# A change to a kernel

A Trainium2 kernel in raw Bass. Each change is traced through the code before it is run; then its result is given, and at the end why.

## The inputs

From the reference program:

~~~python
kernel_name = 'mk_perceiver_d2_seqx_r4_1e10bf'
~~~

The reference program's inputs, by name, type and shape:

~~~text
x: float32 [8, 64, 256]
ctx_1024: float32 [8, 1601, 256]
L0_xattn_Wq: float32 [256, 256]
L0_xattn_Wk: float32 [256, 256]
L0_xattn_Wv: float32 [256, 256]
L0_xattn_Wo: float32 [256, 256]
L0_attn_Wq: float32 [256, 256]
L0_attn_Wk: float32 [256, 256]
L0_attn_Wv: float32 [256, 256]
L0_attn_Wo: float32 [256, 256]
L0_attn_bo: float32 [256]
L0_ffn_Wg: float32 [256, 256]
L0_ffn_bg: float32 [256]
L0_ffn_We: float32 [8, 256, 256]
L0_ffn_be: float32 [8, 256]
L1_xattn_Wq: float32 [256, 256]
L1_xattn_bq: float32 [256]
L1_xattn_Wk: float32 [256, 256]
L1_xattn_bk: float32 [256]
L1_xattn_Wv: float32 [256, 256]
L1_xattn_bv: float32 [256]
L1_xattn_Wo: float32 [256, 256]
L1_xattn_bo: float32 [256]
L1_attn_A: float32 [64, 64]
L1_attn_B: float32 [64, 256]
L1_attn_C: float32 [256, 64]
L1_attn_gamma: float32 [256]
L1_attn_beta: float32 [256]
L1_ffn_router_gate: float32 [8, 256]
L1_ffn_w_gate: float32 [8, 1024, 256]
L1_ffn_router_up: float32 [8, 256]
L1_ffn_w_up: float32 [8, 1024, 256]
L1_ffn_router_down: float32 [8, 1024]
L1_ffn_w_down: float32 [8, 256, 1024]
~~~

## The kernel

This version passes the check below. Parts that the changes do not touch are left out, as marked.

~~~python
from contextlib import ExitStack
import concourse.bass as bass
import numpy as np
from concourse import mybir
F32 = mybir.dt.float32
F16 = mybir.dt.float16
U32 = mybir.dt.uint32
ALU = mybir.AluOpType
ACT = mybir.ActivationFunctionType
AX = mybir.AxisListType
P = 128
D = 256
KC = D // P
B = 8
G = 2 * B
NQ = 64
T = B * NQ
TT = T // P
H = 16
DH = D // H
NP = H // 2
S = 1601
KT = -(-S // P)
HALF = (S + 1) // 2
E = 8
# ... lines 26 to 28 left out
BANK = 512
SIDE = 64
SQUARE = 32
PARTS = 4
VW = DH + 1
GROUPS = H // 4
W_SCALE = 256.0
M_SCALE = 64.0
# ... lines 37 to 43 left out
V_TILES = [range(2 * v, min(2 * v + 2, KT)) for v in range((KT + 1) // 2)]
K_UNITS, V_UNITS = 8, len(V_TILES)
# ... lines 46 to 85 left out
X = [(0, e, 0, 2) for e in range(E)] + [(0, e, 2, 3) for e in range(E)] + [(1, e, 0, 2) for e in range(2)] + \
# ... lines 87 to 111 left out
def events(g, k):
    at = KT * g + k
# ... lines 114 to 122 left out
    for t in range(TT):
        found += [(name, int(name[0] == "q"), t) for name in MID.get(at - KT * (2 * t + 2) - MID_START, [])]
    for t in range(TT - 1):
        ticks = SSM if t < 2 else SSM_THIRD
        found += [(name, 1, t) for name in ticks.get(at - KT * (B + 2 * t + 2) - MID_START, [])]
# ... lines 128 to 133 left out
def scores_first(units):
    at = units.index("S")
    if at and units[at - 1][0] in "KNV":
        return units[:at - 1] + ["S", units[at - 1]] + units[at + 1:]
# ... lines 138 to 140 left out
def has_unit(name, g):
    return name in ("S", "W") or 0 <= round_of(name, g) < G
# ... lines 143 to 146 left out
            "m": 18 + 3 * t}[name[0]]
def place(name, prologue):
    if name[0] in "KNV":
        return int(name[1:]) % 2 if prologue else int(name in SECOND_BANK)
    return 3 if prologue and name[0] == "P" and int(name[1:]) % 2 else 2
# ... lines 152 to 159 stand in the diff
    if name[:2] == "f_" and name[2:].isdigit():
        return "f_r", 8 * t + 2 * int(name[2:]) + 2
    if name[:2] == "s_" and name[2:].isdigit():
        return "scan", 7 * t + int(name[2:]) + 2
    return {"out": ("x_added", TT * layer + t + 1), "a_v": ("a_v", t + 1), "a_qk": ("a_qk", t + 1),
            "a_e": ("a_exp", t + 1), "a_w": ("a_wT", t + 1), "a_z": ("a_z", t + 1), "a_x": ("a_added", t + 1),
            "f_gate": ("f_m", t + 1), "q_make": ("q32_done", TT * layer + t + 1), "s_u": ("scan", 7 * t + 1),
            "s_y": ("gelu", t + 1), "r_logits": ("lgm_in", t + 1), "power": ("am_pow", t + 1)}.get(name)
# ... lines 168 to 174 stand in the diff
        last[at] = read_by(name, r)
    before["q_turn", 0, 0], before["q_make", 0, 0] = None, event_read_by("q_turn", 0, 0)
# ... lines 177 to 183 stand in the diff
                last[at] = read_by(name, r)
            for event in events(g, k):
                if event_read_by(*event):
                    before[event] = last[3]
                    last[3] = event_read_by(*event)
# ... lines 189 to 194 left out
def pairs_and_quarter(i):
    return NP // 2 * (i // NP) + i % 2, i % NP // 2
# ... lines 197 to 202 left out
def build(nc, d, out):
    with ExitStack() as ctx:
        def sb(stack, name, shape, dt=F32):
            return stack.enter_context(nc.sbuf_tensor(name, shape, dt))
        sems = {}
        def sem(name):
            if name not in sems:
                sems[name] = ctx.enter_context(nc.semaphore(name))
            return sems[name]
        def need(eng, name, value):
            if value > 0:
                eng.wait_ge(sem(name), value)
# ... lines 215 to 219 left out
        for i in range(2):
            wkh.append(sb(ctx, f"wkh{i}", [P, KC, D], F16))
            wkl.append(sb(ctx, f"wkl{i}", [P, KC, D], F16))
            wvh.append(sb(ctx, f"wvh{i}", [P, KC, D], F16))
            wvl.append(sb(ctx, f"wvl{i}", [P, KC, D], F16))
# ... lines 225 to 231 stand in the diff
        half = sb(ctx, "half", [P, 1])
        table = sb(ctx, "table", [P, 1])
        bT = sb(ctx, "bT", [P, KC, N])
        cT = sb(ctx, "cT", [N, D])
        rw = sb(ctx, "rw", [P, KC, 2, E])
# ... lines 237 to 245 left out
        SM_IOTA, SM_MIX, SM_HEAD = 2, 10, 18
        with ExitStack() as s:
            am = sb(s, "am", [N, 6, 2, N])
        fb = sb(ctx, "fb", [P, E * D], F16)
        ones16 = sb(ctx, "ones16", [P, P], F16)
        fb32 = sb(ctx, "fb32", [P, E * D // P])
        fbp = sb(ctx, "fbp", [P, 2, E * D // P], F16)
        xn = sb(ctx, "xn", [P, D])
        xnT = sb(ctx, "xnT", [P, KC, P])
        xh = sb(ctx, "xh", [P, KC, P], F16)
        xl = sb(ctx, "xl", [P, KC, P], F16)
# ... lines 257 to 301 left out
        with ExitStack() as s:
            xch.append(sb(s, "xch0", [P, E, KC, T], F16))
            xcl.append(sb(s, "xcl0", [P, E, KC, T], F16))
        aw = sb(ctx, "aw", [P, 4, KC, D])
        wg = sb(ctx, "wg", [P, KC, D])
        fwh = sb(ctx, "fwh", [P, KC, E * D], F16)
        fwl = sb(ctx, "fwl", [P, KC, E * D], F16)
# ... lines 309 to 311 left out
        ks = [sb(ctx, "ks0", [P, NP, S], F16)]
        with ExitStack() as s:
            xch.append(sb(s, "xch1", [P, E, KC, T], F16))
            xcl.append(sb(s, "xcl1", [P, E, KC, T], F16))
            wh = sb(s, "wh", [P, W_RING, KC * E * P], F16)
            wl = sb(s, "wl", [P, W_RING, KC * E * P], F16)
        ks.append(sb(ctx, "ks1", [P, NP, S], F16))
        ch, cl = [sb(ctx, "ch0", [P, KC, S], F16)], [sb(ctx, "cl0", [P, KC, S], F16)]
        kh = sb(ctx, "kh", [P, 2, S], F16)
        kl = sb(ctx, "kl", [P, 2, S], F16)
        k32 = sb(ctx, "k32", [P, 2, QW])
        ch.append(sb(ctx, "ch1", [P, KC, S], F16))
        cl.append(sb(ctx, "cl1", [P, KC, S], F16))
        with ExitStack() as s:
            ih = sb(s, "ih", [P, IT, T], F16)
            il = sb(s, "il", [P, IT, T], F16)
            i32 = sb(s, "i32", [P, 2, T])
            sg = sb(s, "sg", [P, 3, T])
            ldT = sb(s, "ldT", [E, T])
        c32 = [c32a[:, 0, :], c32a[:, 1, :], c32b[:, 0, :], c32b[:, 1, :]]
        v = sb(ctx, "v", [P, KT, H, VW])
        p32 = sb(ctx, "p32", [P, PRING, H * NQ])
        qcur = [sb(ctx, f"qcur{i}", [P, NP, NQ], F16) for i in range(2)]
# ... lines 335 to 341 stand in the diff
        ps = ctx.enter_context(nc.psum_tensor("ps", [P, 8, BANK], F32))
        flat = ps[:, :, :].rearrange("p b c -> p (b c)")
        slot = [flat[:, 2048:2560], flat[:, 2560:3072], flat[:, 3072:4096], flat[:, 1024:2048]]
        mid = ps[:, 3, :]
        pvb = ps[:, 2, 0:GROUPS * NQ].rearrange("p (g q) -> p g q", g=GROUPS)
# ... lines 347 to 350 left out
        def scaled_by_act(i):
            return X_BOTH <= i < len(X) and i % 2 == 1
# ... lines 353 to 363 left out
        def heads_by_dim(q):
            return q.rearrange("p (a c) -> p c a", a=H).unsqueeze(3).broadcast_to([P, DH, H, 4])
        @block.sync
        def _(sp):
            def load(dst, src, name):
                sp.dma_start(dst, src).then_inc(sem(name), 16)
            def load_ctx(n):
# ... lines 371 to 373 left out
                load(c32[ctx_slot(n)][:, 0:w], d["ctxT"][b, :, kc, k0:k0 + w], f"ctx_in{ctx_slot(n)}")
            def load_stage(z):
                if z == STAGE_JOBS - 1:
                    return
                need(sp, "stage_lo", 1 if z == 1 else z - 1 if z > 2 else 0)
# ... lines 379 to 382 left out
                load(stage[stage_at(z)][:, :], src, f"stage_in{stage_at(z)}")
            def store_expert_bias():
                sp.wait_ge(sem("stage_lo"), STAGE_JOBS)
                for n in range(2):
                    load(d["fbparts"][n].rearrange("(p c) -> p c", p=P), fbp[:, n, :], "fb_out")
                sp.wait_ge(sem("fb_out"), 32)
                sp.wait_ge(sem("fb_clear"), 1)
                for n in range(2):
                    load(fb[64 + 32 * n:65 + 32 * n, :], d["fbparts"][n:n + 1, :], "fb_in")
            def restack(r, mt):
                sp.wait_ge(sem("klo_done"), K_UNITS * r + 4 * mt + 4)
                need(sp, "main_mm", 2 * KT * (r - 1) if r > 1 else 0)
                for j in range(4):
                    for n, part in enumerate((kh, kl, kh)):
                        load(ks[r % 2][n + 1:P:PARTS, 4 * mt + j, :], part[32 * j:32 * j + 32, mt, :], f"stacked{mt}")
            def load_queries(r):
                layer, b = r // B, r % B
                sp.wait_ge(sem("q_out"), 48 * (TT * layer + b // 2 + 1))
                need(sp, "main_mm", 2 * KT * (r - 1) if r > 1 else 0)
                if r == 0:
                    sp.wait_ge(sem("qcur_zero"), 1)
                for n, part in enumerate((0, 0, 1)):
                    heads = d["qscratch"][layer, part, :, NQ * b:NQ * b + NQ]
                    load(qcur[r % 2][n + 1:P:PARTS, :, :], heads.rearrange("(j i) q -> i j q", j=NP), "qcur_in")
            def load_high_queries(r):
                layer, b = r // B, r % B
                sp.wait_ge(sem("q_out"), 48 * (TT * layer + b // 2 + 1))
                need(sp, "p_mm", 2 * NP * (r - 1) if r > 1 else 0)
                load(qbcur[r % 2][:, :, :, :], d["qbscratch"][layer, :, b, :, :, :], f"qbcur_in{r % 2}")
            def store_queries(layer, t):
                sp.wait_ge(sem("ql_done"), TT * layer + t + 1)
                sp.wait_ge(sem("qb_ready"), TT * layer + t + 1)
                for part, q in enumerate((qh, ql)):
                    load(d["qscratch"][layer, part, :, P * t:P * t + P].rearrange("(m p) q -> p m q", m=2), q[:, :, :],
                         "q_out")
                load(d["qbscratch"][layer, :, 2 * t:2 * t + 2, :, :, :],
                     qb[:, :, :, :, :, :].rearrange("p b m w h q -> p b m w (h q)"), "q_out")
            def store_parts(b):
                sp.wait_ge(sem("clo_done"), 4 * b + 4)
                for part, c in enumerate((ch, cl)):
                    load(d["cparts"][b, part], c[b % 2][:, :, :], f"parts_stored{b % 2}")
            def load_parts(r, h):
# ... lines 425 to 427 left out
                sp.wait_ge(sem("v_mm"), V_UNITS * (r - 2) + (4 if h == 0 else V_UNITS))
                need(sp, f"parts_in{h}", 32 * b)
                for part, c in enumerate((ch, cl)):
                    load(c[u][:, :, k0:k0 + w], d["cparts"][b, part, :, :, k0:k0 + w], f"parts_in{h}")
            def event(name, layer, t):
                if name == "q_store":
                    store_queries(layer, t)
                elif name == "a_v":
                    sp.wait_ge(sem("a_v"), t + 1)
                    for n in range(2):
                        load(d["scratch"][2 * t + n].rearrange("h s c -> s h c"),
                             a_v[NQ * n:NQ * n + NQ, :].rearrange("s (h c) -> s h c", h=H), "scratch_out")
# ... lines 440 to 461 left out
            for g in range(G):
                for k in range(KT):
# ... lines 464 to 497 left out
                    if (g, k) == (G - 1, 1):
                        sp.wait_ge(sem("main_mm"), 2 * KT * (G - 1))
# ... lines 500 to 509 left out
        def _(pool):
            def load(dst, src, name):
                pool.dma_start(dst, src).then_inc(sem(name), 16)
            def inverse_root(i):
                pool.wait_ge(sem("var_ready"), i + 1)
                nc.gpsimd.tensor_tensor(rstd[:, :], ve[:, :], half[:, :], ALU.pow).then_inc(sem("rstd_ready"), 1)
# ... lines 516 to 520 left out
            def scale_tokens(i):
                r, e, t0, t1 = X[i]
                if i == 0:
                    pool.wait_ge(sem("k_mm"), K_UNITS * B)
                    pool.wait_ge(sem("v_mm"), V_UNITS * B)
                pool.wait_ge(sem("cmb_done"), t1)
                need(pool, "xcT_mm", i - 1)
                for t in range(t0, t1):
                    ins = nc.gpsimd.tensor_scalar(xg[:, i % 2, t - t0, :], xm[:, t, :], cmb[:, TT * r + t, e:e + 1], None,
                                                  ALU.mult)
                ins.then_inc(sem(f"xg_ready{i % 2}"), 1)
            def event(name, layer, t):
# ... lines 533 to 535 left out
                elif name == "x":
                    if t + 2 < len(X) and t + 2 not in (X_THIRD, X_THIRD + 1) and not scaled_by_act(t + 2):
# ... lines 538 to 544 left out
            nc.gpsimd.memset(half[:, :], -0.5).then_inc(sem("half_ready"), 1)
            nc.gpsimd.memset(qcur[0][:, :, :], 0.0)
            nc.gpsimd.memset(qcur[1][:, :, :], 0.0).then_inc(sem("qcur_zero"), 1)
            load(small[:, :], d["small"], "const_in")
            load(bias[:, :, :], d["bias"], "const_in")
            load(rows[:, :, :], d["rows"][:, 0:4, :], "const_in")
# ... lines 551 to 556 stand in the diff
            load(rdw[:, :, :], d["rdw"], "rw_in")
            pool.wait_ge(sem("half_ready"), 1)
            inverse_root(0)
            nc.gpsimd.memset(v[:, :, :, DH:VW], 1.0).then_inc(sem("v_ones"), 1)
            for ku in range(8):
# ... lines 562 to 564 left out
            for g in range(G):
                for k in range(KT):
                    for name in STEP_UNITS[k]:
                        if name[0] in "KN" and has_unit(name, g):
# ... lines 569 to 581 left out
        def _(pe):
            def mm(o, lhsT, rhs, start, stop, shared=False):
                return nc.tensor.matmul(o, lhsT, rhs, start=start, stop=stop, skip_group_check=shared)
# ... lines 585 to 593 left out
            def k_unit(r, ku, o):
# ... lines 595 to 598 left out
                for kc in range(KC):
                    for n, (a, c) in enumerate(((wkh, ch), (wkh, cl), (wkl, ch))):
                        last = mm(o[:, 0:w], a[layer][:, kc, mt * P:mt * P + P], c[u][:, kc, k0:k0 + w],
                                  kc == 0 and n == 0, kc == KC - 1 and n == 2)
                last.then_inc(sem("k_mm"), 1)
            def v_unit(r, vu, o):
                layer, u = r // B, r % 2
                input_ready(r, int(P * (V_TILES[vu][-1] + 1) > HALF))
                for i, kt in enumerate(V_TILES[vu]):
                    n = TILE_ROWS[kt]
                    for kc in range(KC):
                        for m, (c, w) in enumerate(((ch, wvh), (ch, wvl), (cl, wvh))):
                            last = mm(o[0:n, D * i:D * i + D], c[u][:, kc, P * kt:P * kt + n], w[layer][:, kc, :],
                                      kc == 0 and m == 0, kc == KC - 1 and m == 2)
                last.then_inc(sem("v_mm"), 1)
            def p_unit(r, i, o):
# ... lines 615 to 619 left out
                elif i == 0:
                    pe.wait_ge(sem(f"qbcur_in{r % 2}"), 16 * ((r + 1) // 2))
                pe.wait_ge(sem("khi_done"), K_UNITS * r + 4 * mt + quarter + 1)
                for n in range(2):
                    rr = slice(SIDE * n, SIDE * n + SIDE)
# ... lines 625 to 649 stand in the diff
                    if g < 2:
                        pe.wait_ge(sem(f"ones_in{g}"), 16)
                    pe.wait_ge(sem("qcur_in"), 16 * 3 * (g + 1))
                    pe.wait_ge(sem("row_done"), g + 1)
                    for mt in range(2):
                        pe.wait_ge(sem(f"stacked{mt}"), 16 * 12 * (g + 1))
                need(pe, "exp_done", 2 * KT * g + 2 * k)
                for j in range(NP):
                    for side in range(2):
                        rr = slice(SIDE * side, SIDE * side + SIDE)
                        last = mm(ps[0:n, side, NQ * j:NQ * j + NQ], ks[u][rr, j, P * k:P * k + n], qcur[u][rr, j, :],
                                  True, True)
                        if j == NP - 1:
                            last.then_inc(sem("main_mm"), 1)
            def weigh(g, k):
                n, buf = TILE_ROWS[k], (KT * g + k) % PRING
                if k == 0:
                    need(pe, "oT_done", g)
                if k % 2 == 0:
                    pe.wait_ge(sem("v_done"), V_UNITS * g + k // 2 + 1)
                pe.wait_ge(sem("exp_done"), 2 * KT * g + 2 * k + 2)
                for gr in range(GROUPS):
                    for c in range(4):
                        h = 4 * gr + c
                        at = BANK * (h % 2) + NQ * (h // 2)
                        last = mm(pvb[32 * c:32 * c + VW, gr, :], v[0:n, k, h, :], p32[0:n, buf, at:at + NQ],
                                  k == 0 and gr == 0, k == KT - 1, True)
                last.then_inc(sem("pv_mm"), 1)
            def project(o, lhsT, rhs):
                for kc in range(KC):
                    last = mm(o, lhsT[kc], rhs[kc], kc == 0, kc == KC - 1)
                return last
            def transpose_tokens(i):
                r, e, t0, t1 = X[i]
                if i == 0:
                    pe.wait_ge(sem("max_done"), 2 * NP * G)
                    pe.wait_ge(sem("row_done"), G)
                elif i == X_SECOND:
                    pe.wait_ge(sem("exp_done"), 2 * KT * G)
# ... lines 689 to 695 left out
            def gate_part(n, e, t0, t1):
                if e == 0 and t0 == 0:
                    pe.wait_ge(sem("wlo_done"), n + 1)
                    if n == 0:
                        pe.wait_ge(sem("v_done"), V_UNITS * G)
                if n == 0:
                    pe.wait_ge(sem("xcl_ready"), X.index((0, e, t0, t1)) + 1)
# ... lines 703 to 709 left out
            def event(name, layer, t):
# ... lines 711 to 735 left out
                elif name == "power":
# ... lines 737 to 741 left out
                    mm(mid[0:N, N:2 * N], am[:, t, 0, :], am[:, t, 1, :], True, True).then_inc(sem("am_mm"), 1)
# ... lines 743 to 755 left out
                elif name == "a_w":
# ... lines 757 to 760 left out
                    nc.tensor.transpose(mid[:, D:D + P], a_mT[:, :], ident[:, :]).then_inc(sem("a_w_mm"), 1)
# ... lines 762 to 764 left out
                elif name == "a_x":
                    mm(mid[:, D:2 * D], a_m[:, :], a_z[:, :], True, True).then_inc(sem("a_x_mm"), 1)
# ... lines 767 to 769 left out
                elif name[:2] == "f_":
# ... lines 771 to 777 left out
                    mm(mid[:, :], ones16[64:97, :], fb[64:97, c], True, False)
                    for kc in range(KC):
                        for n, (a, w) in enumerate(((xh, fwh), (xh, fwl), (xl, fwh))):
                            last = mm(mid[:, :], a[:, kc, :], w[:, kc, c], False, kc == KC - 1 and n == 2)
# ... lines 782 to 785 left out
                elif name == "s_y":
                    mm(mid[:, 0:D], st_s[:, :, :].rearrange("n b q -> n (b q)"), cT[:, :], True,
                       True).then_inc(sem("y_mm"), 1)
                elif name[:2] == "s_":
                    i = int(name[2:])
                    mm(mid[0:N, 0:2 * (NQ - (1 << i))], am[:, i, 1, :], st_s[:, :, 0:NQ - (1 << i)], True,
                       True).then_inc(sem("scan_mm"), 1)
                elif name == "r_logits":
                    pe.wait_ge(sem("rw_in"), 32)
                    project(mid[:, 0:2 * E], xT, [rw[:, kc, :, :].rearrange("p r e -> p (r e)") for kc in range(KC)])\
                        .then_inc(sem("r_mm"), 1)
            pe.wait_ge(sem("ident_in"), 16)
            for name in PROLOGUE_UNITS:
# ... lines 799 to 812 stand in the diff
                        elif name == "W" and k > 1:
                            for kt in WEIGH_AT[k]:
                                weigh(g, kt)
                        elif name == "W":
                            for kt in WEIGH_AT[k] if g else ():
# ... lines 818 to 838 left out
            def router_down(it):
                pe.wait_ge(sem("inter"), it + 1)
                last = mm(ps[0:E, 1, :], rdw[:, it, :], i32[:, it % 2, :], it == 0, it == IT - 1)
                last.then_inc(sem("rd_mm"), 1)
            for w in range(GATES, 2 * IT):
# ... lines 844 to 847 left out
                for e in range(E):
                    if w == GATES:
                        pe.wait_ge(sem("xcl_ready"), X.index((1, e, 2, 4)) + 1)
# ... lines 851 to 863 left out
            for e in range(E):
# ... lines 865 to 871 left out
                for t in range(TT):
                    o = down_place(e, t)
                    for it in range(IT):
                        c = slice(D * it, D * it + D)
                        for n, (a, b_) in enumerate(((ih, wh), (ih, wl), (il, wh))):
                            last = mm(o, a[:, it, P * t:P * t + P], b_[:, w % W_RING, c], it == 0 and n == 0,
# ... lines 878 to 883 left out
        def _(act):
            def split_stage(z):
# ... lines 886 to 888 left out
                if z < 2:
                    w = s[:, :].rearrange("p (k w c) -> p k w c", k=KC, w=2)
                    nc.scalar.activation(wkh[z][:, :, :], w[:, :, 0, :], ACT.Copy, scale=W_SCALE)
                    ins = nc.scalar.activation(wvh[z][:, :, :], w[:, :, 1, :], ACT.Copy, scale=W_SCALE)
                elif z < 6:
                    ins = nc.scalar.activation(fwh[:, (z - 2) // 2, 1024 * (z % 2):1024 * (z % 2) + 1024], s[:, :],
                                               ACT.Copy, scale=W_SCALE)
                else:
                    ins = nc.scalar.activation(fbp[:, 0, :], fb32[:, :], ACT.Copy, scale=W_SCALE)
                ins.then_inc(sem("stage_hi"), 1)
            def split_ctx(n):
                g, i, s = n // 4, n % 4, ctx_slot(n)
                h, kc, u = i // 2, i % 2, g % 2
                k0, w = HALVES[h]
                act.wait_ge(sem(f"ctx_in{s}"), 16 * ctx_loads(n))
                need(act, "v_mm", V_UNITS * (g - 2) + (4 if h == 0 else V_UNITS))
                need(act, f"parts_stored{u}", 32 * (g // 2))
# ... lines 906 to 912 stand in the diff
                    need(act, "klo_done", K_UNITS * r + i - 1)
                    need(act, f"stacked{mt}", 16 * 12 * r)
                    how = dict(scale=1 / W_SCALE)
                    func = ACT.Copy
# ... lines 917 to 920 left out
                elif letter == "V" and layer == 0:
                    kts = V_TILES[i]
                    n = TILE_ROWS[kts[0]]
                    act.wait_ge(sem("v_mm"), V_UNITS * r + i + 1)
                    need(act, "pv_mm", KT * (r - 1) + kts[-1] + 1)
# ... lines 926 to 940 stand in the diff
                for side in range(2):
                    act.wait_ge(sem("main_mm"), 2 * step + side + 1)
                    nc.scalar.activation(p32[0:n, step % PRING, BANK * side:BANK * side + BANK], ps[0:n, side, :],
                                         ACT.Exp, scale=DH ** -0.5).then_inc(sem("exp_done"), 1)
            def split_w(w):
                act.wait_ge(sem(f"w_in{w % 3}"), 16 * (w // 3 + 1))
                if w == 0:
                    for mt in range(2):
                        act.wait_ge(sem(f"stacked{mt}"), 16 * 12 * G)
                    act.wait_ge(sem("p_mm"), 2 * NP * G)
                    act.wait_ge(sem("klo_done"), K_UNITS * G)
                    act.wait_ge(sem("v_mm"), V_UNITS * G)
                elif w >= W_RING:
                    unit = w - W_RING
                    act.wait_ge(sem("gu_mm"), min(unit + 1, 2 * IT))
                    need(act, "d_mm", unit + 1 - 2 * IT)
                nc.scalar.activation(wh[:, w % W_RING, :], w32[:, w % 3, :], ACT.Copy, scale=W_SCALE)\
                   .then_inc(sem("whi_done"), 1)
            def split_tokens(i):
                r, e, t0, t1 = X[i]
# ... lines 961 to 964 left out
                if r == 1:
                    act.wait_ge(sem("main_mm"), 2 * KT * G)
                o = ps[:, token_bank(i), :].rearrange("p (k c) -> p k c", k=KC)[:, :, 0:P * (t1 - t0)]
                nc.scalar.activation(xch[r][:, e, :, P * t0:P * t1], o, ACT.Copy).then_inc(sem("xch_ready"), 1)
                if scaled_by_act(i + 2):
                    r, e, t0, t1 = X[i + 2]
                    act.wait_ge(sem("cmb_done"), t1)
                    for t in range(t0, t1):
                        ins = nc.scalar.activation(xg[:, i % 2, t - t0, :], xm[:, t, :], ACT.Copy,
                                                   scale=cmb[:, TT * r + t, e:e + 1])
                    ins.then_inc(sem(f"xg_ready{i % 2}"), 1)
            def event(name, layer, t):
                if name.endswith("_turn"):
# ... lines 978 to 981 left out
                    if name == "f_turn":
                        act.wait_ge(sem("xnT_ready"), m + 1)
                        nc.scalar.activation(xh[:, :, :], xnT[:, :, :], ACT.Copy).then_inc(sem("xh_ready"), 1)
                elif name == "q_make":
# ... lines 986 to 988 left out
                    for mt in range(2):
                        o = mid[:, P * mt:P * mt + P]
                        if layer:
                            ins = nc.scalar.activation(q32[:, mt, :], o, ACT.Identity, bias=bias[:, 0, mt:mt + 1])
                        else:
                            ins = nc.scalar.activation(q32[:, mt, :], o, ACT.Copy)
                    ins.then_inc(sem("q32_done"), 1)
                    act.wait_ge(sem("q32_done"), q + 1)
                    need(act, "q_out", 48 * q)
                    nc.scalar.activation(qh[:, :, :], q32[:, :, :], ACT.Copy).then_inc(sem("qh_done"), 1)
                elif name == "q_mask" and layer:
                    for n in range(4):
                        ins = nc.scalar.activation(qb[:, :, :, n // 2, n % 2, :],
                                                   qh[:, :, :].rearrange("p m (b q) -> p b m q", b=2), ACT.Copy,
                                                   scale=small[:, SM_HEAD + n:SM_HEAD + n + 1])
                    ins.then_inc(sem("qb_ready"), 1)
                elif name == "stage":
                    split_stage(t)
                elif name == "power":
                    act.wait_ge(sem("am_mm"), t + 1)
                    nc.scalar.activation(am[:, t + 1, :, :], mid[0:N, 0:2 * N].rearrange("p (w c) -> p w c", w=2),
                                         ACT.Copy).then_inc(sem("am_pow"), 1)
                elif name == "a_qk":
# ... lines 1012 to 1015 left out
                    nc.scalar.activation(a_k[:, :], mid[:, D:2 * D], ACT.Copy).then_inc(sem("a_qk"), 1)
# ... lines 1017 to 1020 left out
                elif name == "a_w":
                    act.wait_ge(sem("a_w_mm"), t + 1)
                    nc.scalar.activation(a_wT[:, :, :], mid[:, 0:D].rearrange("p (k c) -> p k c", k=KC), ACT.Copy)
                    nc.scalar.activation(a_m[:, :], mid[:, D:D + P], ACT.Copy).then_inc(sem("a_wT"), 1)
# ... lines 1025 to 1028 left out
                elif name[:2] == "f_" and name[2:].isdigit():
# ... lines 1030 to 1032 left out
                    for n in range(2):
                        q = 8 * t + 2 * i + n
                        need(act, "f_add", q - 3)
                        nc.scalar.activation(f_y[:, q % 4, :], mid[:, D * n:D * n + D], ACT.Relu,
                                             scale=f_w[:, 2 * i + n:2 * i + n + 1]).then_inc(sem("f_r"), 1)
# ... lines 1038 to 1055 left out
            act.dma_start(ident[:, :], d["ident"]).then_inc(sem("ident_in"), 16)
# ... lines 1057 to 1086 left out
            def inner(it):
                act.wait_ge(sem("gu_mm"), UNITS.index((0, it)) + 1)
                if it == 0:
                    act.wait_ge(sem("pv_mm"), KT * G)
# ... lines 1091 to 1094 left out
                nc.scalar.activation(ih[:, it, :], i32[:, it % 2, :], ACT.Copy).then_inc(sem("ihi_done"), 1)
# ... lines 1096 to 1104 left out
            nc.scalar.activation(ldT[:, :], ps[0:E, 1, :], ACT.Copy).then_inc(sem("ldT_ready"), 1)
# ... lines 1106 to 1111 left out
        def _(dve):
            chained = [0]
            def link(ins):
                chained[0] += 1
                ins.then_inc(sem("dve_chain"), 1)
                dve.wait_ge(sem("dve_chain"), chained[0])
            def stats(src):
                link(nc.vector.bn_stats(st[:, :], src))
                link(nc.vector.bn_aggr(mv[:, :], st[:, :]))
                nc.vector.tensor_scalar(ve[:, :], mv[:, 1:2], LN_EPS, None, ALU.add).then_inc(sem("var_ready"), 1)
            def norm(i, dst, src):
                dve.wait_ge(sem("rstd_ready"), i + 1)
                return nc.vector.tensor_scalar(dst, src, mv[:, 0:1], rstd[:, 0:1], ALU.subtract, ALU.mult)
            def split_stage(z):
                dve.wait_ge(sem("stage_hi"), z + 1)
                s = stage[stage_at(z)]
                if z < 2:
                    w = s[:, :].rearrange("p (k w c) -> p k w c", k=KC, w=2)
                    for n, (hi, lo) in enumerate(((wkh, wkl), (wvh, wvl))):
                        ins = nc.vector.scalar_tensor_tensor(lo[z][:, :, :], w[:, :, n, :], W_SCALE, hi[z][:, :, :],
                                                             ALU.mult, ALU.subtract)
                else:
# ... lines 1134 to 1138 left out
                    ins = nc.vector.scalar_tensor_tensor(lo, s, W_SCALE, hi, ALU.mult, ALU.subtract)
                ins.then_inc(sem("stage_lo"), 1)
            def split_ctx(n):
                g, i, s = n // 4, n % 4, ctx_slot(n)
                h, kc, u = i // 2, i % 2, g % 2
                k0, w = HALVES[h]
                dve.wait_ge(sem("chi_done"), n + 1)
                nc.vector.tensor_tensor(cl[u][:, kc, k0:k0 + w], c32[s][:, 0:w], ch[u][:, kc, k0:k0 + w],
# ... lines 1147 to 1153 stand in the diff
                    dve.wait_ge(sem("v_mm"), V_UNITS * r + i + 1)
                    need(dve, "pv_mm", KT * (r - 1) + kts[-1] + 1)
                    nc.vector.scalar_tensor_tensor(
                        v[0:n, kts[0]:kts[-1] + 1, :, 0:DH],
                        o[0:n, 0:D * len(kts)].rearrange("p (k h d) -> p k h d", h=H, d=DH), 1 / W_SCALE,
                        rows[0:n, 3, :].rearrange("p (h d) -> p h d", h=H).unsqueeze(1)
                        .broadcast_to([n, len(kts), H, DH]), ALU.mult, ALU.add).then_inc(sem("v_done"), 1)
                elif letter == "P":
# ... lines 1162 to 1180 stand in the diff
                link(nc.vector.transpose(sumsT[:, :], ps[:, 2, 0:GROUPS * NQ]))
                link(nc.vector.reciprocal(inverse[:, :], sumsT[:, DH:GROUPS * NQ:SQUARE]))
                link(nc.vector.transpose(rinv[:, :], inverse[:, :].unsqueeze(2)
                                         .broadcast_to([P, GROUPS * NQ // SQUARE, SQUARE])))
                nc.vector.tensor_tensor(oT[:, :, NQ * (r % 2):NQ * (r % 2) + NQ], pvb,
                                        rinv[:, :].rearrange("p (g q) -> p g q", g=GROUPS), ALU.mult)\
                  .then_inc(sem("oT_done"), 1)
            def split_w(w):
                dve.wait_ge(sem("whi_done"), w + 1)
                nc.vector.scalar_tensor_tensor(wl[:, w % W_RING, :], w32[:, w % 3, :], W_SCALE, wh[:, w % W_RING, :],
                                               ALU.mult, ALU.subtract).then_inc(sem("wlo_done"), 1)
            def split_tokens(i):
                r, e, t0, t1 = X[i]
# ... lines 1194 to 1197 left out
            def leading_two(which, n):
                ins = None
                for i in range(3 * TT)[which]:
                    ins = nc.vector.max(top[:, i, :], lgm[:, i, :])
                link(ins)
                for i in range(3 * TT)[which]:
                    ins = nc.vector.max_index(topi[:, i, :], top[:, i, :], lgm[:, i, :])
                link(ins)
# ... lines 1206 to 1208 left out
            def combine(which, n):
                dve.wait_ge(sem("r_exp"), n + 1)
                link(nc.vector.tensor_scalar(prt[:, which, 0:1], pr[:, which, 1:2], 1.0, None, ALU.add))
                link(nc.vector.reciprocal(pr[:, which, 0:1], prt[:, which, 0:1]))
                link(nc.vector.tensor_tensor(prt[:, which, 1:2], pr[:, which, 1:2], pr[:, which, 0:1], ALU.mult))
                for i in range(3 * TT)[which]:
                    nc.vector.tensor_scalar(cmb[:, i, :], small[:, SM_IOTA:SM_IOTA + E], topf[:, i, 0:1],
                                            pr[:, i, 0:1], ALU.is_equal, ALU.mult)
                    ins = nc.vector.tensor_scalar(cmb2[:, i, :], small[:, SM_IOTA:SM_IOTA + E], topf[:, i, 1:2],
# ... lines 1218 to 1226 left out
            def event(name, layer, t):
                xt = x[:, t % TT, :]
                if name == "out":
                    dve.wait_ge(sem("xo_mm"), TT * layer + t + 1)
                    ins = nc.vector.tensor_tensor(xt, xt, mid[:, 0:D], ALU.add)
                    ins.then_inc(sem("x_added"), 1)
# ... lines 1233 to 1255 left out
                elif name == "a_p":
# ... lines 1257 to 1259 left out
                    for n in range(2):
                        ins = nc.vector.tensor_tensor(
# ... lines 1262 to 1264 left out
                    ins.then_inc(sem("a_mT"), 1)
# ... lines 1266 to 1278 left out
                elif name == "f_gate":
# ... lines 1280 to 1282 left out
                    nc.vector.tensor_scalar(f_s[:, 0:1], f_s[:, 2:3], -1.0, None, ALU.mult).then_inc(sem("f_m"), 1)
                elif name == "f_pick":
# ... lines 1285 to 1292 left out
                    nc.vector.tensor_scalar(f_w[:, :], small[:, SM_IOTA:SM_IOTA + E], f_f[:, 0:1], f_s[:, 2:3],
                                            ALU.is_equal, ALU.mult).then_inc(sem("f_w"), 1)
# ... lines 1295 to 1306 left out
                elif name in ("q_mask", "q_store") and not layer:
                    for n in range(2) if name == "q_mask" else range(2, 4):
                        ins = nc.vector.tensor_scalar(qb[:, :, :, n // 2, n % 2, :],
                                                      qh[:, :, :].rearrange("p m (b q) -> p b m q", b=2),
                                                      small[:, SM_HEAD + n:SM_HEAD + n + 1], None, ALU.mult)
                    if name == "q_store":
                        ins.then_inc(sem("qb_ready"), 1)
                elif name in ("s_0", "s_1", "s_2", "s_3", "s_4", "s_5"):
# ... lines 1315 to 1317 left out
                    nc.vector.tensor_tensor(st_s[:, :, back:NQ], st_s[:, :, back:NQ],
                                            mid[0:N, 0:2 * (NQ - back)].rearrange("n (b q) -> n b q", b=2),
# ... lines 1320 to 1323 left out
                elif name == "g_norm":
                    link(norm(stats_index(name, layer, t), g_n[:, :], g_a[:, :]))
                    if t == 0:
                        dve.wait_ge(sem("gamma_in"), 16)
                    link(nc.vector.tensor_tensor(g_a[:, :], g_n[:, :], rows[:, 0, :], ALU.mult))
                    link(nc.vector.tensor_tensor(g_n[:, :], g_a[:, :], rows[:, 1, :], ALU.add))
                elif name == "g_parts":
                    link(nc.vector.tensor_scalar(g_f[:, :], g_n[:, :], 0.0, 0.0, ALU.mult, ALU.is_equal))
                    nc.vector.tensor_scalar(g_m[:, :], g_n[:, :], F32_MAX, None, ALU.is_gt)
                    link(nc.vector.tensor_tensor(g_z[:, :], xt, g_n[:, :], ALU.add))
                elif name == "g_clean":
                    nc.vector.copy_predicated(xt, g_f[:, :], g_z[:, :])
                    link(nc.vector.scalar_tensor_tensor(g_a[:, :], g_n[:, :], -F32_MAX, g_m[:, :], ALU.is_lt,
                                                        ALU.subtract))
                    link(nc.vector.scalar_tensor_tensor(xt, g_a[:, :], -CLAMP, xt, ALU.mult, ALU.add))
# ... lines 1339 to 1343 left out
                      .then_inc(sem("lgm_in"), 1)
                    dve.wait_ge(sem("lgm_in"), t + 1)
                    leading_two(slice(t, 2 * TT, TT), t)
                elif name == "r_pick":
                    combine(slice(t, 2 * TT, TT), t)
# ... lines 1349 to 1354 stand in the diff
            split_stage(0)
            split_ctx(0)
            split_ctx(1)
            dve.wait_ge(sem("const_in"), 64)
# ... lines 1359 to 1364 left out
            split_ctx(2)
            split_ctx(3)
            for name in PROLOGUE_UNITS:
                if name != "Q":
# ... lines 1369 to 1377 stand in the diff
            dve.wait_ge(sem("max_done"), 2 * NP)
            nc.vector.memset(pvb, 0.0).then_inc(sem("pv_clear"), 1)
            for g in range(G):
                for k in range(KT):
                    for name in STEP_UNITS[k]:
                        if name not in ("S", "W") and has_unit(name, g):
# ... lines 1384 to 1398 left out
            for it in range(IT):
# ... lines 1400 to 1403 left out
                link(nc.vector.tensor_scalar(sg[:, 1, :], sg[:, 0, :], 1.0, None, ALU.add))
                link(nc.vector.reciprocal(sg[:, 2, :], sg[:, 1, :]))
                link(nc.vector.tensor_tensor(sg[:, 1, :], sg[:, 2, :], g_ps, ALU.mult))
# ... lines 1407 to 1410 left out
                nc.vector.scalar_tensor_tensor(i32[:, it % 2, :], u_ps, 1 / (W_SCALE * W_SCALE), sg[:, 1, :],
                                               ALU.mult, ALU.mult).then_inc(sem("inter"), 1)
# ... lines 1413 to 1424 left out
            for e in range(E):
# ... lines 1426 to 1430 left out
                for t in range(TT):
# ... lines 1432 to 1434 left out
                    ins = nc.vector.scalar_tensor_tensor(x[:, t, :], o, cmb2[:, 2 * TT + t, e:e + 1], x[:, t, :],
                                                         ALU.mult, ALU.add)
                    if e == E - 1:
                        ins.then_inc(sem("x_final"), 1)
                if e < E - 1:
                    ins.then_inc(sem("y_added"), 1)
def lay_out(a):
# ... lines 1442 to 1445 left out
    d["ctxT"] = a["ctx_1024"].transpose(0, 2, 1).reshape(B, KC, P, S).transpose(0, 2, 1, 3)
    d["wkv"] = np.stack([np.stack([chunks(a[f"L{i}_xattn_Wk"].T), chunks(a[f"L{i}_xattn_Wv"].T)], 2) for i in range(2)])
    d["wq"] = np.stack([chunks(a[f"L{i}_xattn_Wq"].T) for i in range(2)])
    wo = np.zeros((2, 4, 2 * DH, GROUPS, D), np.float32)
    for i in range(2):
        wo[i, :, 0:DH] = a[f"L{i}_xattn_Wo"].T.reshape(GROUPS, 4, DH, D).transpose(1, 2, 0, 3)
    d["wo"] = wo.reshape(2, P, GROUPS, D)
    d["aw"] = np.stack([chunks(a[f"L0_attn_W{n}"]) for n in "qkvo"], 1)
    d["bias"] = np.stack([a["L1_xattn_bq"].reshape(2, P).T, a["L1_xattn_bk"].reshape(2, P).T], 1)
    rows = np.stack([a["L0_attn_bo"], a["L0_ffn_bg"], a["L1_xattn_bo"], a["L1_xattn_bv"], a["L1_attn_gamma"],
                     a["L1_attn_beta"]])
    d["rows"] = np.broadcast_to(rows, (P, 6, D))
# ... lines 1458 to 1460 left out
    d["am"] = np.stack([a["L1_attn_A"], a["L1_attn_A"].T], 1)
    d["bT"] = chunks(a["L1_attn_B"].T)
    d["cT"] = a["L1_attn_C"].T
    d["rw"] = np.stack([chunks(a["L1_ffn_router_gate"].T), chunks(a["L1_ffn_router_up"].T)], 2)
    d["rdw"] = chunks(a["L1_ffn_router_down"].T)
    gu = np.stack([a["L1_ffn_w_gate"], a["L1_ffn_w_up"]])
    d["wgu"] = gu.reshape(2, E, IT, P, KC, P).transpose(2, 0, 5, 4, 1, 3).reshape(2 * IT, P, KC * E * P)
    d["wd"] = a["L1_ffn_w_down"].reshape(E, D, IT, P).transpose(0, 3, 2, 1).reshape(E, P, IT * D)
    d["ident"] = np.eye(P, dtype=np.float32)
    small = np.zeros((P, 24), np.float32)
    small[:, 2:2 + E] = np.arange(E)
    for n in range(2):
        for q in range(4):
            small[:, 10 + 4 * n + q] = (np.arange(P) // NQ == n) & (np.arange(P) % 4 == q)
# ... lines 1475 to 1482 stand in the diff
    from concourse.bass_utils import run_bass_kernel_spmd
    arrays = lay_out({k: np.asarray(w) for k, w in inputs.items()})
    nc = bacc.Bacc("TRN2", target_bir_lowering=False, num_devices=1)
    d = {k: nc.dram_tensor(f"in_{k}", w.shape, mybir.dt.from_np(w.dtype), kind="ExternalInput").ap()
         for k, w in arrays.items()}
    d["scratch"] = nc.dram_tensor("scratch", (B, H, NQ, DH), F32, kind="Internal").ap()
    d["fbparts"] = nc.dram_tensor("fbparts", (2, E * D), mybir.dt.float16, kind="Internal").ap()
    d["cparts"] = nc.dram_tensor("cparts", (B, 2, P, KC, S), mybir.dt.float16, kind="Internal").ap()
    d["qscratch"] = nc.dram_tensor("qscratch", (2, 2, D, T), mybir.dt.float16, kind="Internal").ap()
    d["qbscratch"] = nc.dram_tensor("qbscratch", (2, P, B, 2, 2, 2 * NQ), mybir.dt.float16, kind="Internal").ap()
    out = nc.dram_tensor("out", (T, D), F32, kind="ExternalOutput").ap()
    build(nc, d, out.rearrange("(t p) c -> p t c", p=P))
    r = run_bass_kernel_spmd(nc, [{f"in_{k}": w for k, w in arrays.items()}], core_ids=[0])
    return r.results[0]["out"].reshape(B, NQ, D)
~~~

## The check

Each version is built for the chip and then run in the instruction-level simulator with its race detector on. The run must end, and the outputs must be finite and agree with the reference within bounds. A version can fail by a data race, a semaphore race, a deadlock, NaN or inf, wrong values, a read of memory that it has not written, or a refusal by the build. The simulator fills memory that was never written with NaN and refuses most reads of bytes that still belong to an earlier tile.

## Change 1, to the kernel above

~~~diff
--- before.py
+++ after.py
@@ -152,8 +152,7 @@
 def read_by(name, r):
     i = int(name[1:] or 0)
     return {"K": ("khi_done", K_UNITS * r + i + 1), "N": ("khi_done", K_UNITS * r + i + 1),
-            "V": ("v_done", V_UNITS * r + i + 1), "P": ("max_done", 2 * NP * r + i + 1),
-            "T": ("row_done", r + 1)}[name[0]]
+            "V": ("v_done", V_UNITS * r + i + 1), "P": ("max_done", 2 * NP * r + i + 1)}[name[0]]
 def event_read_by(name, layer, t):
     if name.endswith("_turn"):
         return "xnT_ready", turn_index(name, layer, t) + 1
@@ -168,7 +167,7 @@
 def users_before():
     before, last = {}, {3: ("q32_done", 1)}
     for name in PROLOGUE_UNITS:
-        if name == "Q":
+        if name in ("Q", "T"):
             continue
         r, at = (1 if name[0] == "N" else 0), place(name, True)
         before[name, r] = last.get(at)
@@ -177,7 +176,7 @@
     for g in range(G):
         for k in range(KT):
             for name in STEP_UNITS[k]:
-                if name in ("S", "W") or not has_unit(name, g):
+                if name in ("S", "W", "T") or not has_unit(name, g):
                     continue
                 r, at = round_of(name, g), place(name, False)
                 before[name, r] = last.get(at)
@@ -225,7 +224,6 @@
         wq = sb(ctx, "wq", [P, KC, D])
         wo = sb(ctx, "wo", [P, GROUPS, D])
         ident = sb(ctx, "ident", [P, P])
-        ident16 = sb(ctx, "ident16", [P, P], F16)
         small = sb(ctx, "small", [P, 24])
         bias = sb(ctx, "bias", [P, 2, 2])
         rows = sb(ctx, "rows", [P, 4, D])
@@ -335,7 +333,9 @@
         qbcur = [sb(ctx, f"qbcur{i}", [P, 2, 2, P], F16) for i in range(2)]
         mpart = sb(ctx, "mpart", [P, NP, 4])
         m32 = sb(ctx, "m32", [P, NP])
-        m16 = sb(ctx, "m16", [P, NP], F16)
+        m16 = sb(ctx, "m16", [P, SQUARE], F16)
+        mT = sb(ctx, "mT", [P, SQUARE], F16)
+        at = sb(ctx, "at", [P, NP, NQ], mybir.dt.uint16)
         rinv = sb(ctx, "rinv", [P, GROUPS * NQ])
         sumsT = sb(ctx, "sumsT", [P, GROUPS * NQ])
         inverse = sb(ctx, "inverse", [P, GROUPS * NQ // SQUARE])
@@ -551,6 +551,7 @@
             load(fb32[:, :], d["fb"], "const_in")
             load(wo[:, :, :], d["wo"][0], "wo0_in")
             load(am[:, 0, :, :], d["am"], "am_in")
+            load(at[:, :, :], d["at"], "at_in")
             load(bT[:, :, :], d["bT"], "ssm_in")
             load(cT[:, :], d["cT"], "ssm_in")
             load(rw[:, :, :, :], d["rw"], "rw_in")
@@ -625,25 +626,16 @@
                     last = mm(o[:, BANK * n:BANK * n + w], qbcur[r % 2][rr, mt, j0 % 2, :], kh[rr, mt, k0:k0 + w], True,
                               True)
                 last.then_inc(sem("p_mm"), 1)
-            def t_unit(r, o):
-                if r == 0:
-                    pe.wait_ge(sem("const_ready"), 1)
-                pe.wait_ge(sem("m_ready"), r + 1)
-                for j in range(NP):
-                    last = mm(o[0:1, P * j:P * j + P], m16[:, j:j + 1], ident16[:, :], True, True)
-                last.then_inc(sem("t_mm"), 1)
             def run_unit(name, r, prologue=False):
                 room(name, r)
                 letter, i = name[0], int(name[1:] or 0)
-                o = slot[place(name, prologue)]
+                o = None if letter == "T" else slot[place(name, prologue)]
                 if letter in "KN":
                     k_unit(r, i, o)
                 elif letter == "V":
                     v_unit(r, i, o)
                 elif letter == "P":
                     p_unit(r, i, o)
-                elif letter == "T":
-                    t_unit(r, o)
             def scores(g, k):
                 n, u = TILE_ROWS[k], g % 2
                 if k == 0:
@@ -799,14 +791,14 @@
                 if name == "Q":
                     event("q_turn", 0, 0)
                     event("q_make", 0, 0)
-                else:
+                elif name != "T":
                     run_unit(name, int(name[0] == "N"), True)
             pe.wait_ge(sem("const_in"), 64)
             pe.wait_ge(sem("pv_clear"), 1)
             for g in range(G):
                 for k in range(KT):
                     for name in STEP_UNITS[k]:
-                        if not has_unit(name, g):
+                        if name == "T" or not has_unit(name, g):
                             continue
                         if name == "S":
                             scores(g, k)
@@ -906,7 +898,7 @@
                 nc.scalar.activation(ch[u][:, kc, k0:k0 + w], c32[s][:, 0:w], ACT.Copy).then_inc(sem("chi_done"), 1)
             def after_unit(name, r, prologue=False):
                 letter, i, layer = name[0], int(name[1:] or 0), r // B
-                o = slot[place(name, prologue)]
+                o = None if letter == "T" else slot[place(name, prologue)]
                 if letter in "KN":
                     mt, (k0, w) = i // 4, QUARTERS[i % 4]
                     act.wait_ge(sem("k_mm"), K_UNITS * r + i + 1)
@@ -926,15 +918,6 @@
                     nc.scalar.activation(v[0:n, kts[0]:kts[-1] + 1, :, 0:DH],
                                          o[0:n, 0:D * len(kts)].rearrange("p (k h d) -> p k h d", h=H, d=DH),
                                          ACT.Copy, scale=1 / W_SCALE).then_inc(sem("v_done"), 1)
-                elif letter == "T":
-                    act.wait_ge(sem("t_mm"), r + 1)
-                    need(act, "main_mm", 2 * KT * (r - 1))
-                    act.wait_ge(sem("qcur_in"), 16 * 3 * (r + 1))
-                    for side in range(2):
-                        ins = nc.scalar.activation(qcur[r % 2][SIDE * side:SIDE * side + 1, :, :],
-                                                   o[0:1, :].rearrange("p (j s q) -> p s j q", j=NP, s=2)[:, side],
-                                                   ACT.Copy, scale=-1.0)
-                    ins.then_inc(sem("row_done"), 1)
             def exps(g, k):
                 n, step = TILE_ROWS[k], KT * g + k
                 need(act, "pv_mm", step - PRING + 1)
@@ -1147,7 +1130,7 @@
                                         ALU.subtract).then_inc(sem("clo_done"), 1)
             def after_unit(name, r, prologue=False):
                 letter, i, layer = name[0], int(name[1:] or 0), r // B
-                o = slot[place(name, prologue)]
+                o = None if letter == "T" else slot[place(name, prologue)]
                 if letter == "V" and layer == 1:
                     kts = V_TILES[i]
                     n = TILE_ROWS[kts[0]]
@@ -1162,19 +1145,22 @@
                     j0, quarter = pairs_and_quarter(i)
                     w = QUARTERS[quarter][1]
                     dve.wait_ge(sem("p_mm"), 2 * NP * r + i + 1)
-                    if i == 0:
-                        need(dve, "m32_done", r)
                     nc.vector.reduce_max(mpart[:, j0:j0 + 3:2, quarter],
                                          o.rearrange("p (b c) -> p b c", b=2)[:, :, 0:w],
                                          AX.X).then_inc(sem("max_done"), 1)
                 elif letter == "T":
                     dve.wait_ge(sem("max_done"), 2 * NP * (r + 1))
-                    need(dve, "m_ready", r)
-                    nc.vector.reduce_max(m32[:, :], mpart[:, :, :], AX.X).then_inc(sem("m32_done"), 1)
-                    dve.wait_ge(sem("m32_done"), r + 1)
-                    need(dve, "t_mm", r)
-                    nc.vector.tensor_scalar(m16[:, :], m32[:, :], 1 / M_SCALE, None, ALU.mult)\
-                      .then_inc(sem("m_ready"), 1)
+                    link(nc.vector.reduce_max(m32[:, :], mpart[:, :, :], AX.X))
+                    link(nc.vector.tensor_scalar(m16[:, 0:SQUARE:PARTS], m32[:, :], -1 / M_SCALE, None, ALU.mult))
+                    link(nc.vector.transpose(mT[:, :], m16[:, :]))
+                    if r == 0:
+                        dve.wait_ge(sem("at_in"), 16)
+                    need(dve, "main_mm", 2 * KT * (r - 1))
+                    dve.wait_ge(sem("qcur_in"), 16 * 3 * (r + 1))
+                    nc.vector.copy_predicated(qcur[r % 2][:, :, :].rearrange("p j (b q) -> p (j b) q", b=2),
+                                              at[:, :, :].rearrange("p j (b q) -> p (j b) q", b=2),
+                                              mT[:, :].unsqueeze(1).broadcast_to([P, 2 * NP, SQUARE]))\
+                      .then_inc(sem("row_done"), 1)
             def divide(r):
                 dve.wait_ge(sem("pv_mm"), KT * (r + 1))
                 need(dve, "xo_mm", r // 2)
@@ -1349,6 +1335,7 @@
                     nc.vector.nop().then_inc(sem("cmb_done"), 1)
                 elif name == "x":
                     split_tokens(t)
+            nc.vector.memset(m16[:, :], 0.0)
             dve.wait_ge(sem("x_in"), 16)
             event("q_stats", 0, 0)
             event("q_norm", 0, 0)
@@ -1369,9 +1356,6 @@
                     after_unit(name, int(name[0] == "N"), True)
                 if name in FIRST_CTX_LOW:
                     split_ctx(FIRST_CTX_LOW[name])
-                if name == "P11":
-                    dve.wait_ge(sem("ident_in"), 16)
-                    nc.vector.tensor_copy(ident16[:, :], ident[:, :]).then_inc(sem("const_ready"), 1)
             nc.vector.memset(fb[64:97, :], 0.0).then_inc(sem("fb_clear"), 1)
             nc.vector.memset(ones16[64:97, :], 1.0).then_inc(sem("ones16"), 1)
             dve.wait_ge(sem("v_ones"), 1)
@@ -1475,8 +1459,11 @@
     small[:, 18:22] = np.arange(P)[:, None] // DH % 4 == np.arange(4)
     d["small"] = small
     ones = np.zeros((2, DH, NP, S), np.float16)
-    ones[:, 0] = M_SCALE
+    ones[:, :] = M_SCALE
     d["ones"] = ones.reshape(2 * DH, NP, S)
+    p, j, half = np.ogrid[0:P, 0:NP, 0:2]
+    place_of_max = (p % PARTS == 0) & (p % SQUARE // PARTS == j) & (p // SQUARE % 2 == half)
+    d["at"] = np.repeat(place_of_max, SQUARE, axis=2).astype(np.uint16)
     return {k: np.ascontiguousarray(w) for k, w in d.items()}
 def kernel(**inputs):
     import concourse.bacc as bacc
~~~

### Trace

1. The hunks, in order.
 - `read_by`, `users_before`: unit T loses its read event and no longer takes a turn in any PSUM slot.
 - Tiles: `ident16` goes. `m16` widens to [128,32] fp16. `mT` [128,32] fp16 and `at` [128,8,64] uint16 are new.
 - Pool: a load of `at`, semaphore `at_in`.
 - PE: `t_unit` and both T dispatches go, and with them waits on `const_ready`, `m_ready` and the `t_mm` increment.
 - ACT: the T branch that wrote row 0 of each side of `qcur` and raised `row_done` goes.
 - DVE: T becomes reduce, scale, 32x32 transpose, predicated copy into `qcur`, with `row_done` on the copy. The `m32_done` wait of P goes. `m16` is cleared at the start. The `ident16` copy goes.
 - Host: `ones` is 64 in all its rows, and a mask `d["at"]` is added.

2. Does the maximum land on the right row? P units write 128 output partitions, taken as 64 queries of one head then 64 of the other (`qbcur` is [P,2,2,P], SIDE = 64). `m16[:, 0:SQUARE:PARTS]` gives columns 0,4,...,28, eight of them, equal to NP. A blockwise transpose gives `mT[32b+a, c] = m16[32b+c, a]`. So `mT[32b+4j, c]` is -max/64 of pair j, side b//2, query 32(b%2)+c.

3. The mask holds where `p % 4 == 0`, `p % 32 // 4 == j` and `p // 32 % 2 == half`, thus p = 64·side + 32·half + 4j. For j=0 this is partition 0 for queries 0..31 and partition 32 for 32..63 on side 0. For j=5 it is 20 and 52. For j=7 on side 1 it is 92 and 124. The value copied into `qcur[p, j, 32*half + c]` is `mT[p, c]`, exactly the maximum for that side, pair and query.

4. Does each query get it once? The contraction is over 64 rows, `rr` of one side. Rows with p % 4 = 1,2,3 hold the query parts. Of the 16 rows with p % 4 = 0, only one is non-zero for a given j and q. The rest are zero from the Pool memset of both `qcur` tiles, and later rounds rewrite the same masked places. With `ones[:, :] = M_SCALE` that row contributes 64·(-max/64) = -max. The old path used row 0 only and applied `scale=-1.0` at ACT, so the sign now enters through `-1 / M_SCALE`. Values agree with the old arithmetic.

5. Shapes and operands. `qcur` and `at` both rearrange to [128,16,32]; `mT` broadcasts from [128,1,32] to the same. `np.repeat(place_of_max, SQUARE, axis=2)` gives (128,8,64), matching the tile, and uint16 to uint16 needs no cast, as does any Pool DMA here. All copy operands are in SBUF and start at partition 0, which meets the same-quadrant advice the Trainium skill gives under VectorE. The transpose is per 32x32 block, the form the same page describes. The skill does not say which mask dtypes a predicated copy takes; the mask is as wide as its data. The existing `copy_predicated(xt, g_f[:, :], g_z[:, :])` shows the instruction itself in use.

6. Is every byte of `m16` written before the transpose? The scale writes 8 of 32 columns. `nc.vector.memset(m16[:, :], 0.0)` is the first DVE instruction shown in the main body and covers all 32, so no NaN enters. Between that memset and the transpose stand `link` waits on later DVE instructions, ending in the link on the scale itself.

7. Read-after-write on DVE is a hazard by the VectorE page: the automatic DRAIN after each op does not make it safe. Reduce to scale (`m32`), scale to transpose (`m16`) and transpose to copy (`mT`) are each wrapped in `link`, which increments `dve_chain` and waits for it. These three edges are covered.

8. Reuse across rounds. The old `m32_done` wait stopped P0 of round r+1 from overwriting `mpart` too early. The T reduce is now linked, so DVE passes it only after completion. `mT` is read by the copy of round r and written by the transpose of round r+1; DVE is strict FIFO, and two linked instructions of T(r+1) complete before that transpose issues. `divide` reuses `rinv` with the same shape of ordering. Nothing is left open there.

9. Waits around `qcur`. For r=0: `at_in` ≥ 16, `main_mm` 2·13·(-1) skipped, `qcur_in` ≥ 48. For r=1: `main_mm` 0 skipped, `qcur_in` ≥ 96. For r=2: `main_mm` ≥ 26, so scores of round 0 no longer read tile 0. For r=15: `main_mm` ≥ 364, `qcur_in` ≥ 768. Can the r+1 load raise `qcur_in` early? For r ≥ 1, its own wait is `main_mm` 26r, which needs scores of round r-1 only, so it might be issued near T(r); but the sp queue issues loads of r first. The mixed count is a concern only if r+1's parts fill r's 48.

10. That concern is checked against `main_mm`. The 26r threshold requires the end of round r-1's scores, and scores(r,0) additionally need `row_done` r+1. Loads of r+1 could overlap loads of r only if the latter were still in flight then. The wait values and the load conditions are unchanged from the ACT form, and PE waits on `16 * 3 * (g + 1)` too. The placement of the loads stands in omitted lines; the change does not widen this window by a printed line.

11. Write after the load of r+2 into the same tile: that load needs `main_mm` 26(r+1), whose scores waited on `row_done` r+1. The predicated copy is therefore finished. The Pool memset precedes through `qcur_zero`, waited on by sp.

12. Deadlock: DVE now blocks at T for `qcur_in`, where ACT did before. T follows all P(r), and for r ≥ 1 P(r) needed `qbcur`, whose load waits on the same `q_out` count as `load_queries(r)`. Hence for r ≥ 1 queries are stored already. In the prologue, `fb_clear` comes after T on DVE and `store_expert_bias` waits on it; a stall would need sp to call that before `load_queries(0)`. The call order is in omitted lines, so this stays a residual risk.

13. PSUM: T used slot 2 (banks 6 and 7). With T gone, the next P there follows the previous P's `max_done`. PE skips T before `room`, and ACT falls through with `o = None`; no lookup of a missing key is printed.

14. Names and space: `at` in `weigh` is local, so the tile's name is not rebound by it. `ident16` and `const_ready` have no printed reader left. Growth is 1024 + 64 + 48 - 256 = 880 bytes per partition, small; the total cannot be formed.

15. Weighing: the layout, signs and DVE chain hold. The riskiest access is the predicated copy into `qcur`, closed by `dve.wait_ge(sem("qcur_in"), 16 * 3 * (r + 1))` and `need(dve, "main_mm", 2 * KT * (r - 1))`. Remaining risks are the unseen sp order and the mask dtype. The forecast is that the version passes.

Verdict before the run: it passes the check (chance of passing: 80 in 100).

### Result

The version failed with a semaphore race.

~~~text
SemaphoreRace: DVE (I-17880) waits for semaphore $113 qcur_in >= 48, which can be met by SP (I-76) (incremented it to 16), SP (I-77) (incremented it to 32), SP (I-78) (incremented it to 48) and also by SP (I-78) (incremented it to 48), SP (I-99) (incremented it to 64), SP (I-100) (incremented it to 80): on hardware the wait may pass after either.
~~~

## Trying a fix

The message concerns DVE's new T wait in round 0, `qcur_in` >= 16 * 3 * (0 + 1) = 48. SP I-76, I-77 and I-78 are the three loads of `load_queries(0)`. I-99 and I-100 fit `load_queries(1)`: its `q_out` threshold is also 48 and its `main_mm` need is skipped. Their increments can therefore count towards DVE's 48 while a round 0 load is unfinished. Steps 9 and 10 raised the mixing but dismissed it. Moving T from ACT set it off. A repair must order each round's increments after the previous round's. Placing that on SP inside `load_queries` serves both the DVE and PE waits in every round; a wait at a consumer cannot separate the increments.

~~~diff
--- before.py
+++ after.py
@@ -397,4 +397,5 @@
                         load(ks[r % 2][n + 1:P:PARTS, 4 * mt + j, :], part[32 * j:32 * j + 32, mt, :], f"stacked{mt}")
             def load_queries(r):
+                need(sp, "qcur_in", 48 * r)
                 layer, b = r // B, r % B
                 sp.wait_ge(sem("q_out"), 48 * (TT * layer + b // 2 + 1))
~~~

SP reaches 48 * r only through the three loads of each earlier round, and issues round r after that. Every uncounted increment is then ordered after the counted ones, for DVE and PE alike. The wait depends on DMAs already issued, so it adds no cycle if rounds are loaded in ascending order, and it takes no space. Another ordering that ACT's T branch supplied, or the new predicated copy with its uint16 mask, may still fail behind this fault. Chance of passing: 80 in 100.

The patched version passed the check.

The pass confirms that ordering round r's loads behind `48 * r` removes the race; the version was not run on a chip. This cures the fault for the DVE and PE waits, and gives up overlap between two rounds' query loads and whatever SP would issue meanwhile. "a wait at a consumer cannot separate the increments" is false: loads ordered after that wait are safe too. For the same reason a repair need not order each round's increments after the previous round's, as the try says it must. Why ACT's own wait passed before the change was not traced.

## Why change 1 failed

The deciding rule is that of a wait for at least a count: an increment that it did not count is safe if ordered after the wait, or after the increments that it counted. Round 1's loads had neither order. Before the change ACT held the wait, after `t_mm`; no run shows why it passed there.

The Trainium skill's DMA page reports stale data when two DMAs in flight share a semaphore; no run shows it for this kernel. DVE writes only rows with p % 4 = 0, and PE reads the loaded rows behind the same count and behind `row_done`, `stacked0` and `stacked1` too.

The trace in hindsight. Steps 9 and 10 reached the right place and closed it wrongly. Step 9 asked whether the r+1 load could raise `qcur_in` early, then answered only "For r ≥ 1", with `main_mm` 26r. At r=0 the load has no such wait. It also leaned on "the sp queue issues loads of r first"; issue order does not say which batch completes the count.

For r ≥ 1 the answer was weak too: 26r marks the end of scores of round r-1 and does not show that DVE has passed T(r)'s wait.

Step 10 said the change "does not widen this window by a printed line". The diff removes `act.wait_ge(sem("qcur_in"), 16 * 3 * (r + 1))` and adds the same wait on `dve`. Unchanged numbers were taken for unchanged order, though a different engine now waits. Step 15 then called the predicated copy closed by this very wait. Reading `if r > 1 else 0` beside the single name would have left the suspicion open; the patched version answers it by making SP wait for the earlier rounds' full count. The counts 364 and 768 in step 9 and the 880 bytes in step 14 hold.

To carry over. When a wait on a DMA semaphore moves to another engine, a check that suffices for each round, the first included, is that the next loads on that semaphore are ordered after the wait on its new engine, or after the increments that it counts. Issue order on one queue gives neither; a wait by the issuing engine for the earlier loads' full count gives the second.
